# A change to a kernel

A Trainium2 kernel in Tile for eight cores. Each change is traced through the code before it is run; then its result is given, and at the end why.

## The inputs

From the reference program:

~~~python
kernel_name = 'mk_xattn_ffn_d1_seqx_r8_da9ce2'
~~~

The reference program's inputs, by name, type and shape, before any split over the cores:

~~~text
x: bfloat16 [16, 64, 128]
ctx_1024: bfloat16 [16, 64, 128]
L0_xattn_igate_kernel: bfloat16 [384, 8]
L0_xattn_igate_bias: bfloat16 [8]
L0_xattn_fgate_kernel: bfloat16 [384, 8]
L0_xattn_fgate_bias: bfloat16 [8]
L0_xattn_outnorm_weight: bfloat16 [8, 16]
L0_ffn_g1: bfloat16 [128]
L0_ffn_be1: bfloat16 [128]
L0_ffn_mix_w: bfloat16 [128, 128]
L0_ffn_mix_b: bfloat16 [128]
L0_ffn_g2: bfloat16 [128]
L0_ffn_be2: bfloat16 [128]
L0_ffn_router_w: bfloat16 [128, 8]
L0_ffn_w1: bfloat16 [8, 128, 512]
L0_ffn_b1: bfloat16 [8, 512]
L0_ffn_w2: bfloat16 [8, 512, 128]
L0_ffn_b2: bfloat16 [8, 128]
~~~

## The kernel

This version passes the check below.

~~~python
import numpy as np
from concourse import mybir
from concourse.libnrt import PhysicalAddress, get_dma_mask_from_physical, logical_to_physical_core_id
F32 = mybir.dt.float32
F16 = mybir.dt.float16
BF = mybir.dt.bfloat16
A = mybir.AluOpType
ACT = mybir.ActivationFunctionType
ENG = mybir.EngineType
X = mybir.AxisListType.X
EPS = 1e-5
def input_shard_spec():
    c = ("core_a", "core_b", "hbm")
    return {"x": (c, None, None), "ctx_1024": (c, None, None)}
def _const32():
    ident = np.eye(128, dtype=np.float32)
    eps = np.tile([[EPS * EPS / (1.0 + EPS), EPS]], (128, 1))
    j = np.concatenate([ident - 1.0 / 128, np.full((128, 1), 1.0 / 128)], 1)
    return np.concatenate([eps, j], 1).astype(np.float32)
def _const16():
    k = np.arange(128)
    same_b = k[:, None] // 64 == k[None] // 64
    lsel = -((k[:, None, None] % 64 == np.arange(8)[None, :, None]) & same_b[:, None, :]).astype(np.float16)
    return lsel.reshape(128, -1)
def kernel(tc, ins, outs):
    nc = tc.nc
    out = outs[0]
    ins = {k: a[tuple([slice(None)] * len(a.shape))] for k, a in ins.items()}
    v, s, g, t = nc.vector, nc.scalar, nc.gpsimd, nc.tensor
    NB, S, E = 2, 64, 128
    H, DH = 8, 16
    NE, FF = 8, 512
    P = "L0_ffn_"
    n32j = nc.inline_tensor(_const32(), name="pack32j")
    n16 = nc.inline_tensor(_const16(), name="pack16")
    B2 = [slice(0, 64), slice(64, 128)]
    with (
        tc.sbuf_pool(name="const", bufs=1) as cp,
        tc.sbuf_pool(name="work", bufs=1) as wp,
        tc.sbuf_pool(name="hbuf", bufs=1) as hp,
        tc.psum_pool(name="banks", bufs=1) as qp,
    ):
        def ct(name, shape, dt=F32):
            return cp.tile(shape, dt, name=name)
        def wt(name, shape, dt=F32):
            return wp.tile(shape, dt, name=name)
        psum = qp.tile([128, 8, 512], F32, name="psum")
        def ps(bank, shape):
            if len(shape) == 2:
                return psum[:, bank, 0:shape[1]]
            return psum[:, bank, 0:shape[1] * shape[2]].rearrange("p (a b) -> p a b", a=shape[1])
        xs = wt("xs", [128, E], BF)
        cx = wt("cx", [128, E], BF)
        wg = ct("wg", [128, 2, 3, H], BF)
        bg = ct("bg", [128, 2, H], BF)
        tri_t = ct("tri", [128, 128])
        id_t = ct("id32", [128, 128])
        tri, id32 = tri_t[:], id_t[:]
        k32j = ct("k32j", [128, 131])
        epsA, epsB, jm = k32j[:, 0:1], k32j[:, 1:2], k32j[:, 2:131]
        k16 = ct("k16", [128, 1024], F16)
        lsel = k16[:].rearrange("p (h t) -> p h t", h=H)
        msk = ct("msk", [128, S], BF)
        onw = ct("onw", [128, H, DH], BF)
        mixw = ct("mixw", [128, E], BF)
        cols = ct("cols", [128, 3], BF)
        be2c = ct("be2c", [128, 1], BF)
        w1 = ct("w1", [128, NE, FF], BF)
        w2 = ct("w2", [128, NE, 4, E], BF)
        b1r = ct("b1r", [128, FF], BF)
        kmb = ct("kmb", [128, H], BF)
        b1z = ct("b1z", [128, FF], BF)
        rw = ct("rw", [128, NE], BF)
        b2r = ct("b2r", [128, E], BF)
        idb = ct("idb", [128, 128], BF)
        jnk = ct("jnk", [128, 8])
        neg = ct("neg", [128, S])
        every = wt("every", [128, 8, E], BF)
        cmh = ct("cmh", [128, 128], F16)
        mh = ct("mh", [128, 1])
        vb = wt("vb", [128, NB, H, 34], BF)
        jb = ct("jb", [128, 128], BF)
        idh = ct("idh", [128, 128], F16)
        fi = wt("fi", [128, 2, 64])
        sp = wt("sp", [128, 64])
        x3x = wt("x3x", [128, E + 1])
        x3c = x3x[:, 0:E]
        g2r = ct("g2r", [128, E], BF)
        dbe = ct("dbe", [128, 128], BF)
        one = ct("one", [128, 128], BF)
        with tc.manual_schedule(engines={ENG.PE, ENG.Activation, ENG.DVE, ENG.Pool, ENG.SP}):
            v.memset(b1z[:], 0.0)
            v.memset(idb[:], 0.0)
            v.memset(b1r[:], 0.0)
            v.memset(b2r[:], 0.0)
            v.memset(cmh[:], 0.0)
            nc.sync.dma_start(out=xs[:], in_=ins["x"].rearrange("b s e -> (b s) e"))
            s.dma_start(out=cx[:], in_=ins["ctx_1024"].rearrange("b s e -> (b s) e"))
            nc.sync.dma_start(out=wg[:, 0], in_=ins["L0_xattn_fgate_kernel"].rearrange("(c p) h -> p c h", p=128))
            nc.sync.dma_start(out=bg[:, 0], in_=ins["L0_xattn_fgate_bias"].partition_broadcast(128))
            nc.sync.dma_start(out=wg[:, 1], in_=ins["L0_xattn_igate_kernel"].rearrange("(c p) h -> p c h", p=128))
            nc.sync.dma_start(out=k16[:], in_=n16[:, :])
            nc.sync.dma_start(out=bg[:, 1], in_=ins["L0_xattn_igate_bias"].partition_broadcast(128))
            nc.sync.dma_start(out=onw[:], in_=ins["L0_xattn_outnorm_weight"].partition_broadcast(128))
            nc.sync.dma_start(out=k32j[:], in_=n32j[:, :])
            nc.sync.dma_start(out=mixw[:], in_=ins[P + "mix_w"])
            for j, k in enumerate(["g1", "be1", "mix_b"]):
                nc.sync.dma_start(out=cols[:, j:j + 1], in_=ins[P + k].unsqueeze(1))
            nc.sync.dma_start(out=be2c[:], in_=ins[P + "be2"].unsqueeze(1))
            nc.sync.dma_start(out=g2r[:], in_=ins[P + "g2"].partition_broadcast(128))
            nc.sync.dma_start(out=b1r[0:NE], in_=ins[P + "b1"])
            nc.sync.dma_start(out=rw[:], in_=ins[P + "router_w"])
            for q_ in range(2):
                es = slice(4 * q_, 4 * q_ + 4)
                nc.sync.dma_start(out=w1[:, es], in_=ins[P + "w1"][es].rearrange("e d f -> d e f"))
                nc.sync.dma_start(out=w2[:, es], in_=ins[P + "w2"][es].rearrange("e (p c) d -> p e c d", c=4))
            nc.sync.dma_start(out=b2r[0:NE], in_=ins[P + "b2"])
            wz = b1z[:]
            def warm(tile, n, w=128):
                for _ in range(n):
                    t.matmul(tile[:, 0:w], lhsT=wz[:, 0:128], rhs=wz[:, 0:w], start=True, stop=True, skip_group_check=True)
            wp0 = ps(4, [128, 512])
            warm(wp0, 4, 512)
            g.affine_select(out=idb[:], in_=idb[:], compare_op=A.not_equal, fill=1.0, base=0,
                            pattern=[[-1, 128]], channel_multiplier=1)
            v.memset(kmb[:], 0.25)
            v.memset(id32, 0.0)
            v.memset(tri, 1.0)
            v.memset(msk[:], 0.0)
            g.affine_select(out=kmb[:], in_=kmb[:], compare_op=A.is_ge, fill=0.0, base=0,
                            pattern=[[-DH, H]], channel_multiplier=1)
            g.affine_select(out=kmb[:], in_=kmb[:], compare_op=A.is_ge, fill=0.0, base=DH - 1,
                            pattern=[[DH, H]], channel_multiplier=-1)
            for b in range(NB):
                g.affine_select(out=msk[B2[b]], in_=msk[B2[b]], compare_op=A.is_ge, fill=-30000.0, base=0,
                                pattern=[[1, S]], channel_multiplier=-1)
            g.affine_select(out=tri, in_=tri, compare_op=A.is_ge, fill=0.0, base=0,
                            pattern=[[1, 128]], channel_multiplier=-1)
            g.affine_select(out=id32, in_=id32, compare_op=A.not_equal, fill=1.0, base=0,
                            pattern=[[-1, 128]], channel_multiplier=1)
            v.memset(jnk[:], 1.0)
            s.activation(out=jnk[:, 0:1], in_=jnk[:, 7:8], func=ACT.Softplus)
            v.memset(mh[:], -0.5)
            v.memset(vb[:], 0.0)
            v.memset(fi[:], 0.0)
            v.memset(sp[:], 0.0)
            v.memset(neg[:], -3.0e38)
            v.memset(one[:], 1.0)
            v.memset(x3x[:, E:E + 1], (E * EPS) ** 0.5)
            for b in range(NB):
                v.memset(vb[B2[b], b, :, 32:33], 1.0)
                v.memset(vb[B2[b], b, :, 33:34], -1.0)
            g.memset(every[:], 0.0)
            def stats(src, nm):
                st = wt(nm + "_st", [128, 6])
                mv = wt(nm + "_mv", [128, 2])
                v.bn_stats(out=st[:], in_=src)
                v.bn_aggr(out=mv[:], in_=st[:])
                return mv
            px = ps(0, [128, 128])
            t.matmul(px, lhsT=xs[:], rhs=idb[:], start=True, stop=True)
            xT = wt("xT", [128, 128], BF)
            s.copy(xT[:], px[:])
            mv0 = stats(xs[:], "x0")
            v.memset(tri_t[0:64, 64:128], 0.0)
            ve0 = wt("ve0", [128, 1])
            v.tensor_scalar(out=ve0[:], in0=mv0[:, 1:2], scalar1=EPS, scalar2=None, op0=A.add)
            rs0 = wt("rs0", [128, 1])
            g.tensor_tensor(out=rs0[:], in0=ve0[:], in1=mh[:], op=A.pow)
            v.tensor_scalar(out=jb[:], in0=idb[:], scalar1=-1.0 / 128, scalar2=None, op0=A.add)
            warm(wp0, 3)
            pk = ps(1, [128, 128])
            t.matmul(pk, lhsT=cx[:], rhs=idb[:], start=True, stop=True)
            kT = wt("kT", [128, 128], BF)
            s.copy(kT[:], pk[:])
            c3 = cx[:].rearrange("p (h d) -> p h d", h=H)
            vs = wt("vs", [128, H])
            cg = wt("cg", [128, 2, H])
            wc = ct("wc", [128, 2, H], F16)
            q = wt("q", [128, E], F16)
            def values(b):
                v.scalar_tensor_tensor(out=vb[B2[b], b, :, 0:16], scalar=-1.0 / DH, op0=A.mult, op1=A.add,
                                       in0=vs[B2[b]].unsqueeze(2).to_broadcast([64, H, DH]), in1=c3[B2[b]])
            NA = 4
            halves = ((0, NA), (NA, H - NA))
            pas = [ps(5, [128, NA, S]), ps(6, [128, H - NA, S])]
            def mask(k):
                t.matmul(pas[k][:], lhsT=idb[:], rhs=msk[:].unsqueeze(1).to_broadcast([128, halves[k][1], S]), start=True,
                         stop=False, skip_group_check=True)
            pws = [ps(2, [128, H]), ps(3, [128, H])]
            pcgs = {}
            def gate_w(k):
                t.matmul(pws[k][:], lhsT=jb[:], rhs=wg[:, k, 0], start=True, stop=True)
                v.tensor_copy(wc[:, k], pws[k][:])
            def gate_c(k):
                p = pcgs[k] = ps(7, [128, H])
                t.matmul(p[:], lhsT=kT[:], rhs=wg[:, k, 1], start=True, stop=False)
                t.matmul(p[:], lhsT=kT[:], rhs=wg[:, k, 2], start=False, stop=True)
            def gate_x(k):
                p = ps((2, 3)[k], [128, H])
                t.matmul(p[:], lhsT=xT[:], rhs=wc[:, k], start=True, stop=True)
                v.scalar_tensor_tensor(out=fi[:, k, 0:H], in0=p[:], scalar=rs0[:], in1=cg[:, k], op0=A.mult, op1=A.add)
            warm(wp0, 1)
            gate_w(0)
            mask(0)
            gate_c(0)
            v.tensor_reduce(out=vs[:], in_=c3, axis=X, op=A.add)
            v.tensor_tensor(out=cg[:, 0], in0=pcgs[0][:], in1=bg[:, 0], op=A.add)
            warm(wp0, 1, 64)
            gate_x(0)
            s.activation(out=sp[:, 0:H], in_=fi[:, 0, 0:H], func=ACT.Softplus, scale=-1.0)
            s.preload_act_table_set("natural_log_exp_and_others")
            mask(1)
            gate_w(1)
            gate_c(1)
            v.tensor_copy(cg[:, 1], pcgs[1][:])
            values(0)
            warm(wp0, 3)
            gate_x(1)
            warm(wp0, 1)
            v.tensor_scalar(out=q[:], in0=xs[:], scalar1=mv0[:, 0:1], scalar2=rs0[:], op0=A.subtract, op1=A.mult)
            values(1)
            psc = ps(7, [128, H, S])
            pga = ps(0, [128, S])
            for b in range(NB):
                t.matmul(pga[B2[b]], lhsT=sp[:], rhs=tri[:, B2[b]], start=True, stop=False)
            for b in range(NB):
                t.matmul(pga[B2[b]], lhsT=fi[:, 1], rhs=id32[:, B2[b]], start=False, stop=True)
            m1 = wt("m1", [128, S], BF)
            v.tensor_tensor_scan(out=m1[:], data0=pga[:], data1=neg[:], initial=-3.0e38, op0=A.max, op1=A.max)
            pat = ps(2, [128, H])
            t.matmul(pat[:], lhsT=tri, rhs=sp[:, 0:H], start=True, stop=True)
            pq = ps(1, [128, 128])
            t.matmul(pq[:], lhsT=q[:], rhs=idb[:], start=True, stop=True)
            qT = wt("qT", [128, 128], F16)
            s.copy(qT[:], pq[:])
            ncs = wt("ncs", [128, H])
            v.tensor_copy(ncs[:], pat[:])
            at = wt("at", [128, H])
            v.tensor_tensor(out=at[:], in0=ncs[:], in1=fi[:, 1, 0:H], op=A.add)
            ahl = wt("ahl", [128, 2, H - NA], BF)
            v.tensor_copy(ahl[:, 0], at[:, NA:H])
            v.tensor_tensor(out=ahl[:, 1], in0=at[:, NA:H], in1=ahl[:, 0], op=A.subtract)
            v.tensor_tensor(out=ncs[:], in0=ncs[:], in1=bg[:, 1], op=A.subtract)
            for pa, (h0, n) in zip(pas, halves):
                for h in range(n):
                    t.matmul(pa[:, h], lhsT=lsel[:, h0 + h], rhs=m1[:], start=False, stop=True, skip_group_check=True)
            kblk = wt("kblk", [128, H, 128], BF)
            g.tensor_tensor(out=kblk[:], in0=kT[:].unsqueeze(1).to_broadcast([128, H, 128]),
                            in1=kmb[:].unsqueeze(2).to_broadcast([128, H, 128]), op=A.mult)
            for b in range(NB):
                g.tensor_tensor(out=vb[B2[b], b, :, 16:32], in0=vb[B2[b], b, :, 0:16], in1=onw[B2[b]], op=A.mult)
            for h in range(H):
                for b in range(NB):
                    t.matmul(psc[B2[b], h], lhsT=kblk[:, h, B2[b]], rhs=qT[:, B2[b]], start=True, stop=True, skip_group_check=True)
            for k in range(2):
                t.matmul(pas[1][:], lhsT=idb[:], rhs=ahl[:, k].unsqueeze(2).to_broadcast([128, H - NA, S]),
                         start=False, stop=True, skip_group_check=True)
            pn = ps(3, [128, H])
            for b in range(NB):
                t.matmul(pn[B2[b]], lhsT=m1[:], rhs=lsel[:, :, 64 * b], start=True, stop=True, skip_group_check=True)
            ncm = wt("ncm", [128, H])
            v.tensor_tensor(out=ncm[:], in0=pn[:], in1=ncs[:], op=A.add)
            ex = wt("ex", [128, H, S])
            cT = wt("cT", [128, H, S], F16)
            en = wt("en", [128, H])
            for h in range(NA):
                s.activation(out=ex[:, h], in_=pas[0][:, h], func=ACT.Exp, bias=at[:, h:h + 1])
            s.activation(out=ex[:, NA:H], in_=pas[1][:], func=ACT.Exp)
            s.activation(out=en[:], in_=ncm[:], func=ACT.Exp)
            for hs in (slice(0, 2), slice(2, NA), slice(NA, H)):
                v.tensor_tensor(out=cT[:, hs], in0=psc[:, hs], in1=ex[:, hs], op=A.mult)
            enp = wt("enp", [128, H])
            v.tensor_scalar(out=enp[:], in0=en[:], scalar1=1e-6, scalar2=None, op0=A.add)
            wp1 = ps(0, [128, 512])
            warm(wp1, 6)
            phA = ps(4, [128, H, DH])
            phB = ps(2, [128, H, 18])
            for hr in (range(0, NA), range(NA, H)):
                for o, c in ((phA, slice(0, 16)), (phB, slice(16, 34))):
                    for h in hr:
                        for b in range(NB):
                            t.matmul(o[B2[b], h], lhsT=cT[:, h], rhs=vb[:, b, h, c], start=True, stop=True, skip_group_check=True)
                if hr[0] == 0:
                    warm(wp1, 4)
            t1 = ct("t1", [128, E])
            g.tensor_tensor(out=t1[:], in0=id32, in1=mixw[:], op=A.add)
            g1s = ct("g1s", [128, 1])
            g.tensor_scalar(out=g1s[:], in0=cols[:, 0:1], scalar1=float((1.0 + EPS) ** -0.5), scalar2=None, op0=A.mult)
            jg = ct("jg", [128, E + 1])
            g.tensor_scalar(out=jg[:, 0:E], in0=jm[:, 0:E], scalar1=g1s[:], scalar2=None, op0=A.mult)
            g.tensor_copy(jg[:, E:E + 1], cols[:, 1:2])
            c32 = ct("c32", [128, 1])
            g.tensor_copy(c32[:], cols[:, 2:3])
            g.tensor_tensor(out=dbe[:], in0=idb[:], in1=be2c[:].to_broadcast([128, 128]), op=A.mult)
            pA1 = ps(0, [128, E + 1])
            t.matmul(pA1[:], lhsT=t1[:], rhs=jg[:], start=True, stop=True)
            px2 = ps(4, [128, 128])
            p1s = {}
            PB = (5, 6, 7, 0, 1, 2, 3, 4)
            def pbank(e, bank):
                p1s[e] = ps(bank, [128, 512])
            pbank(0, 5)
            warm(p1s[0], 4)
            sq = wt("sq", [128, H, DH])
            s.activation(out=sq[:], in_=phA[:], func=ACT.Square, scale=0.25)
            t.matmul(px2[:], lhsT=xs[:], rhs=idb[:], start=True, stop=False)
            nx = wt("nx", [128, H])
            v.tensor_reduce(out=nx[:], in_=phB[:, :, 16:18], axis=X, op=A.max)
            n1 = wt("n1", [128, H])
            v.scalar_tensor_tensor(out=n1[:], in0=nx[:], scalar=1e-6, in1=enp[:], op0=A.add, op1=A.max)
            a1t = ct("a1t", [128, E])
            s.copy(a1t[:], pA1[:, 0:E])
            ssq = wt("ssq", [128, H])
            v.tensor_reduce(out=ssq[:], in_=sq[:], axis=X, op=A.add)
            n2 = wt("n2", [128, H])
            v.scalar_tensor_tensor(out=n2[:], in0=n1[:], scalar=1e-6, in1=n1[:], op0=A.mult, op1=A.mult)
            den = wt("den", [128, H])
            v.tensor_tensor(out=den[:], in0=n2[:], in1=ssq[:], op=A.add)
            ldh = wt("ldh", [128, H])
            s.activation(out=ldh[:], in_=den[:], func=ACT.Ln)
            rh = wt("rh", [128, H])
            s.activation(out=rh[:], in_=ldh[:], func=ACT.Exp, scale=-0.5)
            rc = ct("rc", [128, 1])
            v.tensor_scalar(out=rc[:], in0=pA1[:, E:E + 1], scalar1=c32[:, 0:1], scalar2=None, op0=A.add)
            pgj = ps(1, [128, 2, E + 1])
            t.matmul(pgj[:, 0], lhsT=a1t[:], rhs=jm, start=True, stop=True)
            t.matmul(pgj[:, 1], lhsT=rc[:].to_broadcast([128, 128]), rhs=jm, start=True, stop=True)
            warm(p1s[0], 2)
            gj = ct("gj", [128, E + 1], F16)
            s.copy(gj[:], pgj[:, 0])
            crow = ct("crow", [128, E + 1])
            s.copy(crow[:], pgj[:, 1])
            ya = wt("ya", [128, H, DH], F16)
            v.tensor_tensor(out=ya[:], in0=phB[:, :, 0:16], in1=rh[:].unsqueeze(2).to_broadcast([128, H, DH]), op=A.mult)
            x2 = wt("x2", [128, E], F16)
            v.tensor_tensor(out=x2[:], in0=ya[:].rearrange("p h d -> p (h d)"), in1=xs[:], op=A.add)
            def bias1(e, cs=(0, 1, 2, 3)):
                for c in cs:
                    t.matmul(p1s[e][:, 128 * c:128 * c + 128], lhsT=b1r[:, c::4], rhs=idb[:, e:e + 1].to_broadcast([128, 128]),
                             start=(c == cs[0]), stop=False, skip_group_check=True)
            t.matmul(px2[:], lhsT=ya[:].rearrange("p h d -> p (h d)"), rhs=idb[:], start=False, stop=True)
            warm(p1s[0], 4)
            x2T = wt("x2T", [128, 128], F16)
            s.copy(x2T[:], px2[:])
            mv2 = stats(x2[:], "x2")
            pp = ps(3, [128, E + 1])
            t.matmul(pp[:], lhsT=x2T[:], rhs=gj[:], start=True, stop=True)
            for e in range(5):
                if e:
                    pbank(e, PB[e])
                bias1(e)
            pbank(5, PB[5])
            pbank(6, PB[6])
            pbank(7, PB[7])
            bias1(7, (2, 3))
            ldz = wt("ldz", [128, 1])
            s.activation(out=ldz[:], in_=mv2[:, 1:2], func=ACT.Ln, bias=epsB)
            rsz = wt("rsz", [128, 1])
            s.activation(out=rsz[:], in_=ldz[:], func=ACT.Exp, scale=-0.5)
            ld2 = wt("ld2", [128, 1])
            s.activation(out=ld2[:], in_=mv2[:, 1:2], func=ACT.Ln, bias=epsA)
            rs2 = wt("rs2", [128, 1])
            s.activation(out=rs2[:], in_=ld2[:], func=ACT.Exp, scale=-0.5)
            x2c = wt("x2c", [128, E], F16)
            v.tensor_scalar(out=x2c[:], in0=x2[:], scalar1=mv2[:, 0:1], scalar2=None, op0=A.subtract)
            zc = wt("zc", [128, E])
            v.scalar_tensor_tensor(out=zc[:], in0=x2c[:], scalar=rsz[:], in1=crow[:, 0:E], op0=A.mult, op1=A.add)
            v.scalar_tensor_tensor(out=x3c[:, 0:E], in0=pp[:, 0:E], scalar=rs2[:], in1=zc[:], op0=A.mult, op1=A.add)
            xsq = wt("xsq", [128, E + 1])
            ss3 = wt("ss3", [128, 1])
            v.scalar_tensor_tensor(out=xsq[:], in0=x3x[:], scalar=1.0, in1=x3x[:], op0=A.mult, op1=A.mult, accum_out=ss3[:])
            ld3 = wt("ld3", [128, 1])
            s.activation(out=ld3[:], in_=ss3[:], func=ACT.Ln, scale=1.0 / E)
            rs3 = wt("rs3", [128, 1])
            s.activation(out=rs3[:], in_=ld3[:], func=ACT.Exp, scale=-0.5)
            s.activation(out=jnk[:, 0:1], in_=rs3[:], func=ACT.Silu, scale=0.0)
            v.tensor_copy(idh[:], idb[:])
            x3h = wt("x3h", [128, E], F16)
            v.tensor_tensor(out=x3h[:], in0=x3c[:], in1=g2r[:], op=A.mult)
            dg3 = wt("dg3", [128, 128], F16)
            v.tensor_scalar(out=dg3[:], in0=idh[:], scalar1=rs3[:], scalar2=None, op0=A.mult)
            mn3 = wt("mn3", [128, 1])
            v.tensor_scalar(out=mn3[:], in0=pp[:, E:E + 1], scalar1=rs2[:], scalar2=crow[:, E:E + 1], op0=A.mult, op1=A.add)
            pn3 = p1s[7][:, 0:128]
            t.matmul(pn3, lhsT=dbe[:], rhs=one[:], start=False, stop=False, skip_group_check=True)
            t.matmul(pn3, lhsT=x3h[:], rhs=dg3[:], start=False, stop=True, skip_group_check=True)
            bias1(5)
            bias1(6)
            n3T = wt("n3T", [128, 128], F16)
            v.tensor_copy(n3T[:], pn3)
            hes, p2s = {}, {}
            def up(e, cs=(0, 1, 2, 3)):
                for c in cs:
                    t.matmul(p1s[e][:, 128 * c:128 * c + 128], lhsT=w1[:, e, c::4], rhs=n3T[:], start=False, stop=True,
                             skip_group_check=True)
            def hidden(*es):
                he = hp.tile([128, len(es), 512], BF, name=f"he{es[0]}")
                s.activation(out=he[:], in_=psum[:, PB[es[0]]:PB[es[0]] + len(es)], func=ACT.Silu)
                for k, e in enumerate(es):
                    hes[e] = he[:, k]
            def down(e):
                p2 = p2s[e] = ps(PB[e], [128, E])
                for c in range(4):
                    t.matmul(p2[:], lhsT=hes[e][:, 128 * c:128 * c + 128], rhs=w2[:, e, c], start=(c == 0), stop=(c == 3))
            def add(e, acc, o=None):
                o = hp.tile([128, E], F32, name=f"acc{e}") if o is None else o
                v.scalar_tensor_tensor(out=o[:], in0=p2s[e][:], scalar=cmb[:, e:e + 1], in1=acc[:], op0=A.mult, op1=A.add)
                return o
            pl = p1s[7][:, 128:128 + NE]
            t.matmul(pl[:], lhsT=n3T[:], rhs=rw[:], start=False, stop=True, skip_group_check=True)
            up(0)
            hidden(0)
            mx = wt("mx", [128, 8])
            v.max(out=mx[:], in_=pl[:])
            dl = wt("dl", [128, NE])
            v.tensor_scalar(out=dl[:], in0=pl[:], scalar1=mx[:, 0:1], scalar2=None, op0=A.subtract)
            th = wt("th", [128, NE])
            s.activation(out=th[:], in_=dl[:], func=ACT.Tanh, scale=0.5)
            up(1)
            up(2)
            hidden(1, 2)
            acc0 = wt("acc0", [128, E])
            v.scalar_tensor_tensor(out=acc0[:], in0=x3c[:], scalar=mn3[:], in1=x2[:], op0=A.add, op1=A.add)
            dn = wt("dn", [128, NE])
            v.tensor_scalar(out=dn[:], in0=th[:], scalar1=-1.0, scalar2=1.0, op0=A.mult, op1=A.add)
            rdn = wt("rdn", [128, NE])
            v.reciprocal(rdn[:], dn[:])
            pe = wt("pe", [128, NE])
            sm = wt("sm", [128, 1])
            v.scalar_tensor_tensor(out=pe[:], in0=th[:], scalar=1.0, in1=rdn[:], op0=A.add, op1=A.mult, accum_out=sm[:])
            cb = wt("cb", [128, NE])
            v.scalar_tensor_tensor(out=cb[:], in0=pl[:], scalar=mx[:, 1:2], in1=pe[:], op0=A.is_ge, op1=A.mult)
            rsm = wt("rsm", [128, 1])
            v.reciprocal(rsm[:], sm[:])
            cmb = wt("cmb", [128, NE])
            v.tensor_scalar(out=cmb[:], in0=cb[:], scalar1=rsm[:], scalar2=None, op0=A.mult)
            v.tensor_copy(cmh[:, 0:NE], cmb[:])
            cbT = wt("cbT", [128, 128], F16)
            up(3)
            up(4)
            hidden(3, 4)
            down(0)
            up(5)
            up(6)
            hidden(5)
            hidden(6)
            accA = add(0, acc0)
            down(1)
            accB = hp.tile([128, E], F32, name="accB")
            v.tensor_scalar(out=accB[:], in0=p2s[1][:], scalar1=cmb[:, 1:2], scalar2=None, op0=A.mult)
            down(2)
            accA = add(2, accA)
            up(7, (2, 3))
            bias1(7, (0, 1))
            up(7, (0, 1))
            hidden(7)
            pcb = ps(PB[0], [128, 128])
            t.matmul(pcb[:], lhsT=cmh[:], rhs=idb[:], start=True, stop=True)
            v.tensor_copy(cbT[:], pcb[:])
            down(3)
            accB = add(3, accB)
            down(4)
            accA = add(4, accA)
            psb = ps(PB[1], [128, E])
            t.matmul(psb[:], lhsT=cbT[:], rhs=b2r[:], start=True, stop=True)
            nb = wt("nb", [128, E])
            v.tensor_tensor(out=nb[:], in0=psb[:], in1=accB[:], op=A.add)
            tot = wt("tot", [128, E])
            v.tensor_tensor(out=tot[:], in0=nb[:], in1=accA[:], op=A.add)
            down(5)
            tot = add(5, tot)
            mine = wt("mine", [128, E], BF)
            down(6)
            tot = add(6, tot)
            down(7)
            add(7, tot, mine)
        with tc.collective(replica_groups=[list(range(8))], shared_outs=[every[:]], sems=1) as cc:
            (recv,) = cc.sems
            for arm in tc.SwitchCoreId([ENG.Pool], n=128):
                rank = arm.logical % 8
                root = PhysicalAddress.from_phys(logical_to_physical_core_id(arm.logical - rank, arm.node_id_4))
                mask = get_dma_mask_from_physical(arm.pa.phys, root.phys)
                cc.remote_dma(every[:, rank], mine[:], remote_sem=recv, pid=root.pnc,
                              routing_id=root.rid, dma_engine_mask=mask)
                if rank == 0:
                    total = sum(
                        get_dma_mask_from_physical(
                            logical_to_physical_core_id(arm.logical + r, arm.node_id_4), root.phys).bit_count()
                        for r in range(8))
                    cc.wait_inc(recv, total, acquire=[every[:]])
        nc.sync.dma_start(out=out.rearrange("b s e -> (b s) e").rearrange("(k p) e -> p k e", k=8), in_=every[:])
~~~

## The check

Each version is built for the chip and then run in the instruction-level simulator with its race detector on. The run must end, and the outputs must be finite and agree with the reference within bounds. A version can fail by a data race, a semaphore race, a deadlock, NaN or inf, wrong values, a read of memory that it has not written, or a refusal by the build. The simulator fills memory that was never written with NaN and refuses most reads of bytes that still belong to an earlier tile. Tile gives a tile its slot at its first write; tiles of one tag take their slots in the order in which the code first writes them, while other ready work may be reordered; a deadlock over slots is found when the kernel is built.

## Change 1, to the kernel above

~~~diff
--- before.py
+++ after.py
@@ -32,6 +32,7 @@
     NE, FF = 8, 512
     P = "L0_ffn_"
     n32j = nc.inline_tensor(_const32(), name="pack32j")
+    every = nc.dram_tensor("every", [1024, E], BF)
     n16 = nc.inline_tensor(_const16(), name="pack16")
     B2 = [slice(0, 64), slice(64, 128)]
     with (
@@ -71,11 +72,12 @@
         kmb = ct("kmb", [128, H], BF)
         b1z = ct("b1z", [128, FF], BF)
         rw = ct("rw", [128, NE], BF)
+        rwh = ct("rwh", [128, NE], BF)
         b2r = ct("b2r", [128, E], BF)
         idb = ct("idb", [128, 128], BF)
         jnk = ct("jnk", [128, 8])
         neg = ct("neg", [128, S])
-        every = wt("every", [128, 8, E], BF)
+        zz = ct("zz", [128, 1024], BF)
         cmh = ct("cmh", [128, 128], F16)
         mh = ct("mh", [128, 1])
         vb = wt("vb", [128, NB, H, 34], BF)
@@ -150,7 +152,6 @@
             for b in range(NB):
                 v.memset(vb[B2[b], b, :, 32:33], 1.0)
                 v.memset(vb[B2[b], b, :, 33:34], -1.0)
-            g.memset(every[:], 0.0)
             def stats(src, nm):
                 st = wt(nm + "_st", [128, 6])
                 mv = wt(nm + "_mv", [128, 2])
@@ -290,6 +291,9 @@
             jg = ct("jg", [128, E + 1])
             g.tensor_scalar(out=jg[:, 0:E], in0=jm[:, 0:E], scalar1=g1s[:], scalar2=None, op0=A.mult)
             g.tensor_copy(jg[:, E:E + 1], cols[:, 1:2])
+            g.memset(zz[:], 0.0)
+            nc.sync.dma_start(out=every[:, :].rearrange("(p k) e -> p (k e)", k=8), in_=zz[:])
+            g.tensor_scalar(out=rwh[:], in0=rw[:], scalar1=0.5, scalar2=None, op0=A.mult)
             c32 = ct("c32", [128, 1])
             g.tensor_copy(c32[:], cols[:, 2:3])
             g.tensor_tensor(out=dbe[:], in0=idb[:], in1=be2c[:].to_broadcast([128, 128]), op=A.mult)
@@ -408,27 +412,25 @@
                 v.scalar_tensor_tensor(out=o[:], in0=p2s[e][:], scalar=cmb[:, e:e + 1], in1=acc[:], op0=A.mult, op1=A.add)
                 return o
             pl = p1s[7][:, 128:128 + NE]
-            t.matmul(pl[:], lhsT=n3T[:], rhs=rw[:], start=False, stop=True, skip_group_check=True)
+            t.matmul(pl[:], lhsT=n3T[:], rhs=rwh[:], start=False, stop=True, skip_group_check=True)
             up(0)
-            hidden(0)
             mx = wt("mx", [128, 8])
             v.max(out=mx[:], in_=pl[:])
-            dl = wt("dl", [128, NE])
-            v.tensor_scalar(out=dl[:], in0=pl[:], scalar1=mx[:, 0:1], scalar2=None, op0=A.subtract)
             th = wt("th", [128, NE])
-            s.activation(out=th[:], in_=dl[:], func=ACT.Tanh, scale=0.5)
+            s.activation(out=th[:], in_=pl[:], func=ACT.Tanh, scale=-1.0, bias=mx[:, 0:1])
+            hidden(0)
             up(1)
             up(2)
             hidden(1, 2)
             acc0 = wt("acc0", [128, E])
             v.scalar_tensor_tensor(out=acc0[:], in0=x3c[:], scalar=mn3[:], in1=x2[:], op0=A.add, op1=A.add)
             dn = wt("dn", [128, NE])
-            v.tensor_scalar(out=dn[:], in0=th[:], scalar1=-1.0, scalar2=1.0, op0=A.mult, op1=A.add)
+            v.tensor_scalar(out=dn[:], in0=th[:], scalar1=1.0, scalar2=None, op0=A.add)
             rdn = wt("rdn", [128, NE])
             v.reciprocal(rdn[:], dn[:])
             pe = wt("pe", [128, NE])
             sm = wt("sm", [128, 1])
-            v.scalar_tensor_tensor(out=pe[:], in0=th[:], scalar=1.0, in1=rdn[:], op0=A.add, op1=A.mult, accum_out=sm[:])
+            v.scalar_tensor_tensor(out=pe[:], in0=th[:], scalar=1.0, in1=rdn[:], op0=A.subtract, op1=A.mult, accum_out=sm[:])
             cb = wt("cb", [128, NE])
             v.scalar_tensor_tensor(out=cb[:], in0=pl[:], scalar=mx[:, 1:2], in1=pe[:], op0=A.is_ge, op1=A.mult)
             rsm = wt("rsm", [128, 1])
@@ -441,33 +443,33 @@
             up(4)
             hidden(3, 4)
             down(0)
+            accA = wt("accA", [128, E])
+            v.tensor_scalar(out=accA[:], in0=p2s[0][:], scalar1=cmb[:, 0:1], scalar2=None, op0=A.mult)
             up(5)
-            up(6)
             hidden(5)
-            hidden(6)
-            accA = add(0, acc0)
             down(1)
-            accB = hp.tile([128, E], F32, name="accB")
-            v.tensor_scalar(out=accB[:], in0=p2s[1][:], scalar1=cmb[:, 1:2], scalar2=None, op0=A.mult)
+            accA = add(1, accA)
             down(2)
-            accA = add(2, accA)
             up(7, (2, 3))
             bias1(7, (0, 1))
             up(7, (0, 1))
-            hidden(7)
             pcb = ps(PB[0], [128, 128])
             t.matmul(pcb[:], lhsT=cmh[:], rhs=idb[:], start=True, stop=True)
             v.tensor_copy(cbT[:], pcb[:])
-            down(3)
-            accB = add(3, accB)
-            down(4)
-            accA = add(4, accA)
+            up(6)
+            hidden(6)
+            hidden(7)
             psb = ps(PB[1], [128, E])
             t.matmul(psb[:], lhsT=cbT[:], rhs=b2r[:], start=True, stop=True)
             nb = wt("nb", [128, E])
-            v.tensor_tensor(out=nb[:], in0=psb[:], in1=accB[:], op=A.add)
+            v.tensor_tensor(out=nb[:], in0=psb[:], in1=acc0[:], op=A.add)
+            accA = add(2, accA)
+            down(3)
+            accB = add(3, nb)
+            down(4)
+            accA = add(4, accA)
             tot = wt("tot", [128, E])
-            v.tensor_tensor(out=tot[:], in0=nb[:], in1=accA[:], op=A.add)
+            v.tensor_tensor(out=tot[:], in0=accA[:], in1=accB[:], op=A.add)
             down(5)
             tot = add(5, tot)
             mine = wt("mine", [128, E], BF)
@@ -475,18 +477,20 @@
             tot = add(6, tot)
             down(7)
             add(7, tot, mine)
-        with tc.collective(replica_groups=[list(range(8))], shared_outs=[every[:]], sems=1) as cc:
-            (recv,) = cc.sems
+        with tc.collective(replica_groups=[list(range(8))], shared_outs=[every[:, :]], sems=2) as cc:
             for arm in tc.SwitchCoreId([ENG.Pool], n=128):
                 rank = arm.logical % 8
-                root = PhysicalAddress.from_phys(logical_to_physical_core_id(arm.logical - rank, arm.node_id_4))
-                mask = get_dma_mask_from_physical(arm.pa.phys, root.phys)
-                cc.remote_dma(every[:, rank], mine[:], remote_sem=recv, pid=root.pnc,
-                              routing_id=root.rid, dma_engine_mask=mask)
+                phys = [logical_to_physical_core_id(arm.logical - rank + r, arm.node_id_4) for r in range(8)]
+                root = PhysicalAddress.from_phys(phys[0])
+                masks = [get_dma_mask_from_physical(p, phys[0]) for p in phys]
+                cc.remote_dma(every[128 * rank:128 * rank + 128, :], mine[:], remote_sem=cc.sems[rank // 4], pid=root.pnc,
+                              routing_id=root.rid, dma_engine_mask=masks[rank])
                 if rank == 0:
-                    total = sum(
-                        get_dma_mask_from_physical(
-                            logical_to_physical_core_id(arm.logical + r, arm.node_id_4), root.phys).bit_count()
-                        for r in range(8))
-                    cc.wait_inc(recv, total, acquire=[every[:]])
-        nc.sync.dma_start(out=out.rearrange("b s e -> (b s) e").rearrange("(k p) e -> p k e", k=8), in_=every[:])
+                    for k in range(2):
+                        total = sum(m.bit_count() for m in masks[4 * k:4 * k + 4])
+                        cc.wait_inc(cc.sems[k], total, acquire=[every[512 * k:512 * k + 512, :]])
+        flat = out.rearrange("b s e -> (b s) e")
+        for k, q_ in enumerate((nc.sync, s)):
+            rows = slice(512 * k, 512 * k + 512)
+            q_.dma_start(out=flat[rows].rearrange("(p k) e -> p (k e)", k=32),
+                         in_=every[rows, :].rearrange("(p k) e -> p (k e)", k=32))
~~~

### Trace

1. Hunks in order.
   - `every` becomes `nc.dram_tensor("every", [1024, E], BF)`; the SBUF tile and its Pool memset go.
   - New const tiles: `zz` [128,1024] BF and `rwh` [128,8] BF.
   - Pool memset of `zz`, SP DMA `zz` to `every`, Pool `rwh = 0.5 * rw`.
   - The router matmul takes `rwh`; `dl` goes; Tanh reads PSUM with `scale=-1.0, bias=mx[:, 0:1]`; `hidden(0)` moves after it; `dn` and `pe` are rewritten.
   - The expert tail is reordered, `acc0` enters at `nb`, and `accA` is a work tile.
   - The collective targets DRAM rows, with two semaphores and two waits.
   - The output leaves by two DMAs, on SP and ACT.

2. Space. The old `every` took 8*128*2 = 2048 B per partition, and `zz` takes 1024*2 = 2048 B. `rwh` adds 16 B. `accA` (512 B) and tag `acc1` appear; hidden-pool `acc0` and `accB` disappear, as does `dl`. The net change is negligible. All new names are distinct within their pools, so no tag waits on an earlier tile.

3. Zero fill. `every[:, :].rearrange("(p k) e -> p (k e)", k=8)` gives p = 128 and 8*128 = 1024 elements, matching `zz`. Both are BF, so SP needs no cast. `g.memset(zz[:], 0.0)` is written first and precedes the DMA through Tile's read-after-write edge. Does anyone read `every` unwritten? Cores of rank 1 to 7 send elsewhere and then read their own `every`; this fill covers all 1024 rows.

4. `rwh`. Pool reads `rw` in SBUF, loaded by the earlier SP DMA, and writes SBUF, which is legal for Pool. The read is the `pl` matmul, far later. Halving BF values is exact in the normal range, so `pl` is exactly half the old logits up to subnormals.

5. Router algebra. Let l be the full logits and M their maximum. `mx` column 0 is M/2. `th = tanh(-l/2 + M/2)`, the negative of the old `th`. `dn = th + 1` equals the old `1 - th_old`. `pe = (th - 1) * rdn` equals -(1+th_old)/(1-th_old), that is, -exp(l-M). For the top expert: th 0, dn 1, pe -1. For a far expert: th 1, dn 2, pe 0. Does the sign leak? `sm` is the sum and is at most -1, `cb` is the masked negative value, and `cmb = cb * rsm` is negative times negative, so positive. The mask `pl >= mx[:, 1:2]` compares halves with halves. The weights are as before, and no division by zero arises.

6. Tanh operands. ScalarE may read PSUM; `mx` is a written F32 [128,1] SBUF pointer. `pl` sits at `p1s[7]`, bank PB[7] = 4, columns 128:136. DVE `max` reads bank 4, then ACT Tanh depends on `mx`, so those two reads are ordered. DVE `cb` depends on `pe`, hence on `th`, so it follows the Tanh read. PE meanwhile does `up(0)` in bank 5, `up(1)` in 6 and `up(2)` in 7. ACT now waits for `mx` before `hidden(0)`; `mx` needs only the `pl` matmul, so no cycle arises.

7. Bank 4 bits. `bias1(7, (2, 3))` started at column 256, clearing the bank's bits; `pn3` and `pl` overwrite their clear columns. `up(7, (2, 3))` adds onto set bits. `bias1(7, (0, 1))` then has start at c = 0, clearing all bits but no data; c = 1 overwrites columns 128:256, and `up(7, (0, 1))` adds. The relative order in the diff is unchanged. The `cb` read of `pl` is written well before these, so overwriting it is guarded by the bank dependency.

8. Tail banks: e0 in 5, e1 in 6, e2 in 7, e3 in 0, e4 in 1, e5 in 2, e6 in 3, e7 in 4.
   - `down(0)` writes bank 5 after `hidden(0)`. `accA` reads it before `pcb = ps(PB[0], ...)` overwrites it.
   - `down(1)` writes bank 6; `add(1, accA)` reads it before `psb` overwrites it.
   - `down(2)` writes bank 7, and the postponed `add(2, accA)` is its reader. Does anything write bank 7 between them? `up(7)` uses 4, `pcb` 5, `up(6)` 3 and `psb` 6, so nothing does.
   - `up(6)` is moved behind `pcb`; `bias1(6)` in bank 3 came earlier, and `hidden(6)` follows `up(6)`.
   - `hidden(7)` follows both halves of `up(7)` and precedes `down(7)`.

9. Cycle check on the fixed per-engine orders. PE `pcb` waits for `cmh` and the `accA` read; these wait for `cmb` and `down(0)`, both earlier. PE `psb` waits for `cbT` and the `add(1)` read, which need `pcb` and `down(1)`, both earlier on PE. ACT `hidden(6)` and `hidden(7)` need only earlier PE work. Every edge points backwards in the written order, so no deadlock appears.

10. Sum. `accA` collects e0, e1, e2, e4. `nb` is the b2 term plus `acc0`; `accB = add(3, nb)`. `tot` joins them, then e5, e6 and e7 follow, the last into `mine`. Each term occurs once. `acc0` is no longer in `add(0, ...)`, and `psb[:] ... in1=acc0[:]` replaces it. Only one PSUM tensor input stands in each DVE instruction.

11. Collective, by ranks. Rank 0 writes rows 0:128, rank 3 writes 384:512 on `cc.sems[0]`; rank 4 writes 512:640 and rank 7 writes 896:1024 on `cc.sems[1]`. The root waits on sem 0 for the bits of `masks[0:4]`, then on sem 1 for `masks[4:8]`. `masks[rank]` is computed from the same physical pair the sender uses; `phys[rank]` is the arm's own core. Can a wait be met by other increments? Each total is the full count of its four senders, so no partial value suffices.

12. Could a peer's write overtake the root's zero fill? `shared_outs=[every[:, :]]` names the whole tensor, and the fill is an earlier local access to it. The internals of the ready handshake for DRAM are not printed. The removed memset had the same duty towards peers, but here a DMA must have completed; its completion semaphore is what the handshake has to follow. Nothing printed excludes DRAM from that tracking. HBM is a reachable remote DMA destination: the Trainium skill, in "Debugging Trainium Hangs", speaks of a remote DMA into HBM.

13. Output. `rows` is 0:512, then 512:1024; `(p k)` with k = 32 gives 16 by 4096 elements on both sides. The old layout sent `every[p, k]` to row 128k+p; the new DRAM row 128*rank+p is that same row, so a straight copy is right. The DMAs are HWDGE on SP and ACT with BF source as before, no cast. Each reads a half acquired by `acquire=[every[512 * k:512 * k + 512, :]]`. They write disjoint output rows, so the absence of order between them is harmless.

14. Weighing. Router sign, bank reuse, sums, counts and layouts all close. The riskiest new access is the remote write into DRAM `every` against the local zero-fill DMA; the line that closes it is `shared_outs=[every[:, :]]`, together with the two acquires before the reads. Remaining doubt lies in the unseen handling of a plain DRAM tensor there. The forecast is that the version passes.

Verdict before the run: it passes the check (chance of passing: 79 in 100).

### Result

The version passed the check.

## Why change 1 passed

A near version read memory that it had not written, or went out of bounds:

~~~text
concourse.bass_interp.WorkerFailure: Worker process crashed during simulation: 1 (exit code 1), 2 (exit code 1), 3 (exit code 1), 4 (exit code 1), 5 (exit code 1), 6 (exit code 1), 7 (exit code 1), 8 (exit code 1)
Worker 1 raised RuntimeError: Attempt to read data for sbuf tensor zz_131 (id: 30) accessed memory that's uninitialized
(The other workers' errors are in this exception's `raised`, and on stderr.)
~~~

From that version to this one:

~~~diff
--- before.py
+++ after.py
@@ -117,5 +117,4 @@
                 nc.sync.dma_start(out=w1[:, es], in_=ins[P + "w1"][es].rearrange("e d f -> d e f"))
                 nc.sync.dma_start(out=w2[:, es], in_=ins[P + "w2"][es].rearrange("e (p c) d -> p e c d", c=4))
-            nc.sync.dma_start(out=every[:, :].rearrange("(p k) e -> p (k e)", k=8), in_=zz[:])
             nc.sync.dma_start(out=b2r[0:NE], in_=ins[P + "b2"])
             wz = b1z[:]
@@ -154,5 +153,4 @@
                 v.memset(vb[B2[b], b, :, 32:33], 1.0)
                 v.memset(vb[B2[b], b, :, 33:34], -1.0)
-            g.memset(zz[:], 0.0)
             def stats(src, nm):
                 st = wt(nm + "_st", [128, 6])
@@ -294,4 +292,6 @@
             g.tensor_scalar(out=jg[:, 0:E], in0=jm[:, 0:E], scalar1=g1s[:], scalar2=None, op0=A.mult)
             g.tensor_copy(jg[:, E:E + 1], cols[:, 1:2])
+            g.memset(zz[:], 0.0)
+            nc.sync.dma_start(out=every[:, :].rearrange("(p k) e -> p (k e)", k=8), in_=zz[:])
             g.tensor_scalar(out=rwh[:], in0=rw[:], scalar1=0.5, scalar2=None, op0=A.mult)
             c32 = ct("c32", [128, 1])
@@ -427,11 +427,15 @@
             dn = wt("dn", [128, NE])
             v.tensor_scalar(out=dn[:], in0=th[:], scalar1=1.0, scalar2=None, op0=A.add)
+            rdn = wt("rdn", [128, NE])
+            v.reciprocal(rdn[:], dn[:])
             pe = wt("pe", [128, NE])
             sm = wt("sm", [128, 1])
-            v.scalar_tensor_tensor(out=pe[:], in0=th[:], scalar=1.0, in1=dn[:], op0=A.subtract, op1=A.divide, accum_out=sm[:])
+            v.scalar_tensor_tensor(out=pe[:], in0=th[:], scalar=1.0, in1=rdn[:], op0=A.subtract, op1=A.mult, accum_out=sm[:])
             cb = wt("cb", [128, NE])
             v.scalar_tensor_tensor(out=cb[:], in0=pl[:], scalar=mx[:, 1:2], in1=pe[:], op0=A.is_ge, op1=A.mult)
+            rsm = wt("rsm", [128, 1])
+            v.reciprocal(rsm[:], sm[:])
             cmb = wt("cmb", [128, NE])
-            v.tensor_scalar(out=cmb[:], in0=cb[:], scalar1=sm[:], scalar2=None, op0=A.divide)
+            v.tensor_scalar(out=cmb[:], in0=cb[:], scalar1=rsm[:], scalar2=None, op0=A.mult)
             v.tensor_copy(cmh[:, 0:NE], cmb[:])
             cbT = wt("cbT", [128, 128], F16)
~~~

The easiest place to break was the local zero fill of the DRAM `every`. Ranks 1 to 7 need its zeros: they send to the root's buffer and still read their own `every` in the two output DMAs. The root's rows are all overwritten by the eight senders, but every core executes the fill and so reads `zz`. In this version `g.memset(zz[:], 0.0)` is written first and the SP DMA `in_=zz[:]` right after it, so the DMA reads written bytes and the dependency makes it wait for Pool.

The near version had the DMA beside the weight loads, ahead of `wz = b1z[:]`, and the memset only after the `vb` memsets. Tile takes a read-after-write edge from the written order, so a reader placed before the only writer gets none. The message names the tensor, `zz_131`, as uninitialized on worker 1; all eight workers crashed, and the other seven errors are not printed. That rule comes from the code's order and the message.

The other risks close too. The negated router cancels: `pe` and its sum `sm` are both negative, so `cmb` is positive. Each PSUM bank is read before reuse. The two `cc.wait_inc` declarations hold the later reads of rows 0:512 and 512:1024 for the full count of four senders each. `shared_outs=[every[:, :]]` covers the local fill against peers' writes; the simulator accepted this, and a chip was not run.

The trace in hindsight. Step 3 decided it: `g.memset(zz[:], 0.0)` stands before the DMA, and the near version shows that order was the danger.

Step 11 is false in "The root waits on sem 0 for the bits of `masks[0:4]`, then on sem 1": by default `cc.wait_inc` executes nothing and holds no engine. It declares the counts, and the root's later accesses of each acquired half wait. Its totals and row ranges recount correctly.

Step 12 rested on the unprinted handshake for a DRAM tensor. The pass settles, for the simulator only, that the remote writes and the fill are ordered there. The bank map, router algebra and 16 by 4096 output shape recount as stated.

To carry over. When a zero source tile and the DMA that reads it are added or moved, check that the memset is written before the DMA in the kernel's order, since a reader written ahead of its only writer gets no edge to it.
